# A change to a kernel

A Trainium2 kernel in Tile for eight cores. Each change is traced through the code before it is run; then its result is given, and at the end why.

## The inputs

From the reference program:

~~~python
kernel_name = 'mk_seq_preln_d1_jaxref_r8_ee496f'
~~~

The reference program's inputs, by name, type and shape, before any split over the cores:

~~~text
L0_attn_x: bfloat16 [1, 2048, 256]
L0_attn_Wq: bfloat16 [256, 256]
L0_attn_bq: bfloat16 [256]
L0_attn_Wk: bfloat16 [256, 64]
L0_attn_bk: bfloat16 [64]
L0_attn_Wv: bfloat16 [256, 64]
L0_attn_bv: bfloat16 [64]
L0_attn_Wo: bfloat16 [256, 256]
L0_attn_bo: bfloat16 [256]
L0_ffn_gate_w: bfloat16 [64, 256]
L0_ffn_experts_w1: bfloat16 [64, 176, 256]
L0_ffn_experts_w2: bfloat16 [64, 256, 176]
L0_ffn_shared_gate_up: bfloat16 [704, 256]
L0_ffn_shared_down: bfloat16 [256, 352]
~~~

## The kernel

This version passes the check below.

~~~python
import numpy as np
import ml_dtypes
import concourse.bass as bass
import concourse.tile as tile
from concourse import mybir
F32 = mybir.dt.float32
BF = mybir.dt.bfloat16
I32 = mybir.dt.int32
ACT = mybir.ActivationFunctionType
ALU = mybir.AluOpType
AX = mybir.AxisListType
NEG = -1.0e30
EPS = 1e-5
SHIFT = 66.0
SH = ("core_a", "core_b", "hbm")
def input_shard_spec():
    return {
        "L0_ffn_experts_w1": (SH, None, None),
        "L0_ffn_experts_w2": (SH, None, None),
    }
def _tables():
    freqs = 10000.0 ** (-(np.arange(0, 256, 2, dtype=np.float32) / np.float32(256)))
    freqs = freqs[:8].astype(np.float32)
    tab = np.zeros((8, 128, 514), np.float32)
    msk = np.zeros((8, 128, 384), np.float32)
    p = np.arange(128)
    d = p % 32
    isk = d >= 16
    m = (d % 16) // 2
    r = p % 32
    sgn = np.where(d % 2 == 0, -1.0, 1.0)
    for c in range(8):
        t = (8 * np.arange(256) + c).astype(np.float32)
        ang = (t[None, :] * freqs[m][:, None]).astype(np.float32)
        tab[c, :, 0:256] = np.where(isk[:, None], np.cos(ang), 1.0)
        tab[c, :, 256:512] = np.where(isk[:, None], np.sin(ang) * sgn[:, None], 0.0)
        tab[c, :, 512] = isk
        tab[c, :, 513] = d == 0
        ck = np.repeat(np.arange(8), 32)
        ik = np.tile(np.arange(32), 8)
        msk[c, :, 0:256] = np.where(
            (8 * ik + ck)[None, :] > (8 * r + c)[:, None], NEG, 0.0)
        ck = np.repeat(np.arange(8), 16)
        ik = np.tile(np.arange(16), 8)
        msk[c, :, 256:384] = np.where(
            ((8 * ik + ck)[None, :] > (8 * r + c)[:, None]) & (r < 16)[:, None], NEG, 0.0)
    fix = np.zeros((128, 128 + 128 + 64), np.float32)
    fix[:, 0:128] = np.eye(128)
    fix[:, 128:256] = (r[:, None] == (np.arange(128) % 32)[None, :])
    fix[:, 256:320] = (r[:, None] == (np.arange(64) % 16)[None, :])
    return tab, msk.astype(ml_dtypes.bfloat16), fix.astype(ml_dtypes.bfloat16)
SWAP = [i ^ 1 for i in range(32)]
SUMS = [16 + (i % 16) for i in range(32)]
CH = [128, 128, 96]
PIECES = [(0, 2), (2, 4), (4, 8), (8, 11)]
def kernel(tc, ins, outs):
    nc = tc.nc
    V, S, G, T, Y = nc.vector, nc.scalar, nc.gpsimd, nc.tensor, nc.sync
    x_in = ins["L0_attn_x"]
    out = outs[0]
    tab_np, msk_np, fix_np = _tables()
    tab_d = nc.inline_tensor(tab_np.reshape(1024, 514), name="tabs")
    msk_d = nc.inline_tensor(msk_np.reshape(1024, 384), name="masks")
    fix_d = nc.inline_tensor(fix_np, name="fixed")
    with tc.sbuf_pool(name="const", bufs=1) as cp, \
            tc.sbuf_pool(name="work", bufs=2) as wp, \
            tc.psum_pool(name="psS", bufs=2) as psS, \
            tc.psum_pool(name="psP", bufs=2) as psP, \
            tc.psum_pool(name="psY", bufs=1) as psY, \
            tc.psum_pool(name="psV", bufs=1) as psV:
        def big(dtype=F32, shape=(128, 2, 512)):
            return psS.tile(list(shape), dtype, name="S", tag="S")
        def ph_(dtype=F32, shape=(128, 512)):
            return psP.tile(list(shape), dtype, name="P", tag="P")
        def one(dtype=F32, shape=(128, 512)):
            return psP.tile(list(shape), dtype, name="M", tag="P")
        pid = Y.partition_id()
        xt = cp.tile([128, 2, 256], BF, name="xt")
        xv = x_in[0].rearrange("(a p c) h -> p a c h", a=2, p=128, c=8)
        Y.dma_start(out=xt[:].unsqueeze(2), in_=xv[:, :, bass.ds(pid, 1), :])
        wk0 = cp.tile([128, 2, 64], BF, name="wk0")
        wv0 = cp.tile([128, 2, 64], BF, name="wv0")
        wq0 = cp.tile([128, 2, 256], BF, name="wq0")
        fix = cp.tile([128, 320], BF, name="fix")
        S.dma_start(out=fix[:], in_=fix_d[:, :])
        S.dma_start(out=wk0[:], in_=ins["L0_attn_Wk"].rearrange("(k p) n -> p k n", p=128))
        S.dma_start(out=wv0[:], in_=ins["L0_attn_Wv"].rearrange("(k p) n -> p k n", p=128))
        S.dma_start(out=wq0[:], in_=ins["L0_attn_Wq"].rearrange("(k p) n -> p k n", p=128))
        tab = cp.tile([128, 514], F32, name="tab")
        Y.dma_start(out=tab[:], in_=tab_d[bass.ds(pid * 128, 128), :])
        msk = cp.tile([128, 384], BF, name="msk")
        Y.dma_start(out=msk[:], in_=msk_d[bass.ds(pid * 128, 128), :])
        w1r = cp.tile([128, 11, 256], BF, name="w1r", tag="R1")
        w1v = ins["L0_ffn_experts_w1"].rearrange("e i h -> (e i) h").rearrange("(p u) h -> p u h", u=11)
        Y.dma_start(out=w1r[:], in_=w1v)
        w2r = cp.tile([128, 2, 8, 176], BF, name="w2r", tag="R2")
        w2v = ins["L0_ffn_experts_w2"].rearrange("e (k p) i -> p k e i", p=128)
        for k in range(2):
            Y.dma_start(out=w2r[:, k], in_=w2v[:, k])
        wo = cp.tile([128, 4, 256], BF, name="wo")
        gwr = cp.tile([64, 256], BF, name="gwr")
        sur = cp.tile([128, 6, 256], BF, name="sur")
        sdr = cp.tile([128, 2, 352], BF, name="sdr")
        gu = ins["L0_ffn_shared_gate_up"]
        ident = fix[:, 0:128]
        oh1 = fix[:, 128:256]
        oh2 = fix[:, 256:320]
        wrm = cp.tile([128, 512], BF, name="wrm")
        V.memset(wrm[:], 0.0)
        wkv = cp.tile([128, 2, 4, 32], BF, name="wkv")
        wq = cp.tile([128, 2, 4, 4, 32], BF, name="wq")
        V.memset(wq[:], 0.0)
        bkv = cp.tile([128, 4, 32], BF, name="bkv")
        V.memset(bkv[:], 0.0)
        bq = cp.tile([128, 4, 4, 32], BF, name="bq")
        V.memset(bq[:], 0.0)
        ones = cp.tile([128, 256], BF, name="ones")
        V.memset(ones[:], 1.0)
        cst = cp.tile([128, 4], F32, name="cst")
        V.memset(cst[:, 0:1], 0.0)
        V.memset(cst[:, 1:2], -SHIFT)
        V.memset(cst[:, 2:4], -0.5)
        S.dma_start(out=bkv[0:1, :, 16:32], in_=ins["L0_attn_bk"].rearrange("(g d) -> g d", g=4).unsqueeze(0))
        S.dma_start(out=bkv[0:1, :, 0:16], in_=ins["L0_attn_bv"].rearrange("(g d) -> g d", g=4).unsqueeze(0))
        bqs = cp.tile([1, 256], BF, name="bqs")
        S.dma_start(out=bqs[:], in_=ins["L0_attn_bq"][:].unsqueeze(0))
        G.tensor_copy(out=bq[0:1, :, :, 16:32], in_=bqs[:].rearrange("o (g h d) -> o h g d", g=4, h=4))
        S.preload_act_table_set("exp_and_others")
        G.memset(wo[:], 0.0)
        V.tensor_copy(out=wkv[:, :, :, 0:16], in_=wv0[:].rearrange("p k (g d) -> p k g d", g=4))
        V.tensor_copy(out=wkv[:, :, :, 16:32], in_=wk0[:].rearrange("p k (g d) -> p k g d", g=4))
        for k in range(2):
            V.tensor_copy(out=wq[:, k, :, :, 16:32], in_=wq0[:, k, :].rearrange("p (g h d) -> p h g d", g=4, h=4))
        def warm(n):
            mw = big()[:, 0]
            for i in range(n):
                T.matmul(mw, lhsT=wrm[:, 0:128], rhs=wrm[:], start=True, stop=True)
        for g in range(4):
            Y.dma_start(out=wo[32 * g:32 * g + 16, :, :],
                        in_=ins["L0_attn_Wo"][64 * g:64 * g + 64, :].rearrange("(h d) n -> d h n", d=16))
        Y.dma_start(out=wo[16:32, 0, :], in_=ins["L0_attn_bo"][:].unsqueeze(0).broadcast_to([16, 256]))
        Y.dma_start(out=gwr[:], in_=ins["L0_ffn_gate_w"][:, :])
        for half in range(2):
            base = 352 * half
            Y.dma_start(out=sur[:, 3 * half:3 * half + 2, :],
                        in_=gu[base:base + 256, :].rearrange("(k p) h -> p k h", p=128))
            Y.dma_start(out=sur[0:96, 3 * half + 2, :], in_=gu[base + 256:base + 352, :])
        Y.dma_start(out=sdr[:], in_=ins["L0_ffn_shared_down"].rearrange("(k p) i -> p k i", p=128))
        esel = cp.tile([64, 64, 16], BF, name="esel")
        G.tensor_copy(out=esel[:], in_=ident[0:64, 0:64].unsqueeze(2).broadcast_to([64, 64, 16]))
        def layernorm(srcs, dsts, tag):
            n = len(srcs)
            st = wp.tile([128, n, 6], F32, name="lnst", tag=f"lnst{tag}")
            mv = wp.tile([128, n, 2], F32, name="lnmv", tag=f"lnmv{tag}")
            rs = wp.tile([128, 2, n], F32, name="lnrs", tag=f"lnrs{tag}")
            for i in range(n):
                V.bn_stats(out=st[:, i], in_=srcs[i])
            for i in range(n):
                V.bn_aggr(out=mv[:, i], in_=st[:, i])
            V.tensor_scalar_add(out=rs[:, 0], in0=mv[:, :, 1], scalar1=EPS)
            G.tensor_tensor(out=rs[:, 1], in0=rs[:, 0], in1=cst[:, 2:2 + n], op=ALU.pow)
            for i in range(n):
                V.tensor_scalar(out=dsts[i], in0=srcs[i], scalar1=mv[:, i, 0:1], scalar2=rs[:, 1, i:i + 1],
                                op0=ALU.subtract, op1=ALU.mult)
        groups = [list(range(8))]
        kvm = cp.tile([128, 256], BF, name="kvm")
        kva = cp.tile([128, 8, 256], BF, name="kva")
        wpk = cp.tile([128, 11, 512], BF, name="wpk")
        wall = [cp.tile([128, 8, 512 * (e - s)], BF, name=f"wall{s}") for s, e in PIECES]
        ym = [cp.tile([128, 256], BF, name=f"ym{a}") for a in range(2)]
        ya = [cp.tile([128, 8, 256], BF, name=f"ya{a}") for a in range(2)]
        NP = len(PIECES)
        with tc.collective(replica_groups=groups,
                           shared_outs=[kva[:]] + [w[:] for w in wall] + [y[:] for y in ya],
                           sems=3 + NP) as cc, tc.manual_schedule(engines={mybir.EngineType.PE}):
            if True:
                warm(18)
                xn = cp.tile([128, 2, 256], BF, name="xn", tag="XN")
                xT = cp.tile([128, 2, 256], BF, name="xT")
                layernorm([xt[:, 0, :], xt[:, 1, :]], [xn[:, 0, :], xn[:, 1, :]], "0")
                pt = one(BF, (128, 2, 2, 128))
                for a in range(2):
                    for k in range(2):
                        T.transpose(pt[:, k, a, :], xn[:, a, 128 * k:128 * k + 128], ident)
                V.tensor_copy(out=xT[:], in_=pt[:].rearrange("p k a t -> p k (a t)"))
                cosT, sinT = tab[:, 0:256], tab[:, 256:512]
                pkv = one(F32, (128, 256))[:]
                for k in range(2):
                    T.matmul(pkv, lhsT=wkv[:, k].rearrange("p g d -> p (g d)"), rhs=xT[:, k, :],
                             start=(k == 0), stop=False)
                T.matmul(pkv, lhsT=bkv[:].rearrange("p g d -> p (g d)"), rhs=ones[:], start=False, stop=True)
                t0 = wp.tile([128, 256], F32, name="t0", bufs=1)
                t1 = wp.tile([128, 256], F32, name="t1", bufs=1)
                V.stream_shuffle(out=t1[:], in_=pkv, mask=SWAP)
                V.tensor_tensor(out=t0[:], in0=pkv, in1=cosT, op=ALU.mult)
                V.tensor_tensor(out=t1[:], in0=t1[:], in1=sinT, op=ALU.mult)
                V.tensor_tensor(out=kvm[:], in0=t0[:], in1=t1[:], op=ALU.add)
                cc.remote_dma_broadcast_einops(kva[:], kvm[:], remote_sem=cc.sems[0],
                                               repeat="R p f -> S p R f")
                cc.wait_inc(cc.sems[0], 16, acquire=[kva[:]])
                q1 = cp.tile([128, 8, 4, 32], BF, name="q1")
                q2 = cp.tile([128, 8, 4, 32], BF, name="q2")
                def qproj(a):
                    pq = ph_()[:] if a == 0 else psY.tile([128, 512], F32, name="pq1", tag="Y")[:]
                    q0a = wp.tile([128, 4, 128], F32, name="q0a", tag="hb", bufs=2)
                    q0b = wp.tile([128, 4, 128], F32, name="q0b", tag="hb", bufs=2)
                    sl = slice(128 * a, 128 * a + 128)
                    pq3 = pq.rearrange("p (h t) -> p h t", h=4)
                    for h in range(4):
                        for k in range(2):
                            T.matmul(pq3[:, h, :], lhsT=wq[:, k, h].rearrange("p g d -> p (g d)"),
                                     rhs=xT[:, k, sl], start=(k == 0), stop=False)
                        T.matmul(pq3[:, h, :], lhsT=bq[:, h].rearrange("p g d -> p (g d)"),
                                 rhs=ones[:, 0:128], start=False, stop=True)
                    cosb = cosT[:, sl].unsqueeze(1).broadcast_to([128, 4, 128])
                    sinb = sinT[:, sl].unsqueeze(1).broadcast_to([128, 4, 128])
                    V.stream_shuffle(out=q0b[:].rearrange("p h t -> p (h t)"), in_=pq, mask=SWAP)
                    V.tensor_tensor(out=q0a[:], in0=pq3, in1=cosb, op=ALU.mult)
                    V.tensor_tensor(out=q0b[:], in0=q0b[:], in1=sinb, op=ALU.mult)
                    V.tensor_tensor(out=q1[:, 4 * a:4 * a + 4].rearrange("p b h i -> p h b i"),
                                    in0=q0a[:].rearrange("p h (b i) -> p h b i", b=4),
                                    in1=q0b[:].rearrange("p h (b i) -> p h b i", b=4), op=ALU.add)
                qproj(0)
                def w1t(o, u0, n):
                    for i in range(n):
                        for k in range(2):
                            T.transpose(o[:, i, 128 * k:128 * k + 128], w1r[:, u0 + i, 128 * k:128 * k + 128], ident)
                def w2t(o, u0, n):
                    for i in range(n):
                        for k in range(2):
                            T.transpose(o[:, i, 256 + 128 * k:384 + 128 * k],
                                        w2r[:, k].rearrange("p e (r u) -> p (e r) u", u=11)[:, :, u0 + i], ident)
                wA = big(BF, (128, 4, 512))
                w1t(wA, 0, 4)
                w2t(wA, 0, 4)
                S.copy(wpk[:, 0:2, :], wA[:, 0:2, :])
                S.copy(wpk[:, 2:4, :], wA[:, 2:4, :])
            def wsend(i):
                us, ue = PIECES[i]
                cc.remote_dma_broadcast_einops(wall[i][:], wpk[:, us:ue, :].rearrange("p u f -> p (u f)"),
                                               remote_sem=cc.sems[1 + i], repeat="R p f -> S p R f")
                cc.wait_inc(cc.sems[1 + i], 16, acquire=[wall[i][:]])
            def wlate(u0):
                n = min(2, 11 - u0)
                o = (psY if u0 % 4 == 0 else psV).tile([128, 2, 512], BF, name="wl", tag="Y" if u0 % 4 == 0 else "pv")
                w1t(o, u0, n)
                w2t(o, u0, n)
                S.copy(wpk[:, u0:u0 + n, :], o[:, 0:n, :])
            wsend(0)
            wsend(1)
            kau = cp.tile([128, 16, 8, 16], BF, name="kau")
            vau = cp.tile([128, 16, 4, 32], BF, name="vau")
            vre = cp.tile([128, 16, 8, 16], BF, name="vre", tag="R3")
            mpad = cp.tile([128, 8, 4, 32], BF, name="mpad")
            G.memset(mpad[:], 0.0)
            G.memset(vau[:], 1.0)
            kv5 = kva[:].rearrange("p c (j i) -> p j c i", i=16)
            p1n = {"n": 0, "y": False}
            def p1_step(b, g):
                ck, ni = (8, 32) if b == 0 else (1, 32 * b + 32)
                p1n["n"] += 1
                if p1n["n"] % 3 == 0 and p1n["y"]:
                    mb = psY.tile([128, 512], F32, name="mY", tag="Y")
                else:
                    mb = one()
                r = slice(32 * g, 32 * g + 32)
                o = mb[:, 0:ck * ni].rearrange("p (c i) -> p c i", c=ck)
                T.matmul(o, lhsT=q1[r, b].rearrange("p h i -> p (h i)"), rhs=kva[r, 0:ck, 0:ni],
                         start=True, stop=False)
                T.matmul(o[:, :, ni - 32:ni], lhsT=oh1[r, :],
                         rhs=msk[r, 0:32 * ck].rearrange("p (c i) -> p c i", c=ck),
                         start=False, stop=True)
                V.tensor_reduce(out=mpad[:, b, g, 0:1], in_=mb[:, 0:ck * ni], axis=AX.X, op=ALU.max, negate=True)
            def p1_fin(b):
                mt = one(BF, (128, 128))
                T.transpose(mt[:], mpad[:, b].rearrange("p g d -> p (g d)"), ident)
                V.tensor_tensor(out=q2[:, b], in0=mt[:].rearrange("p (h i) -> p h i", h=4),
                                in1=q1[:, b], op=ALU.add)
            def p1_steps(b):
                return [lambda g=g: p1_step(b, g) for g in range(4)] + [lambda: p1_fin(b)]
            on = cp.tile([128, 4, 256], BF, name="on")
            sr = cp.tile([128, 2, 4, 128], F32, name="sr", tag="R3")
            pvs = {}
            def qk(b, js, gp, bias):
                nj = 2 * b + 2
                s2 = big()
                pb = wp.tile([128, 2, 512], BF, name="pb", tag="pb", bufs=6)
                n = 0
                for jj, j in enumerate(js):
                    lh = j == nj - 1
                    w = 64 if lh else 128
                    for gg in range(2):
                        r = slice(64 * gp + 32 * gg, 64 * gp + 32 * gg + 32)
                        qs = q2[r, b, :, 16:32] if lh else q2[r, b]
                        T.matmul(s2[:, gg, 128 * jj:128 * jj + w].rearrange("p (h i) -> p h i", h=4),
                                 lhsT=kau[r, j].rearrange("p c i -> p (c i)"), rhs=qs,
                                 start=True, stop=(j < nj - 2))
                    if j >= nj - 2:
                        for gg in range(2):
                            r = slice(64 * gp + 32 * gg, 64 * gp + 32 * gg + 32)
                            o = s2[:, gg, 128 * jj:128 * jj + w]
                            o = o if lh else o.rearrange("p (h i) -> p h i", h=4)[:, :, 0:16]
                            rh = oh2[r, :] if lh else oh2[r, :].rearrange("p (h i) -> p h i", h=4)
                            T.matmul(o, lhsT=msk[r, 256:384], rhs=rh, start=False, stop=True)
                    n += w
                S.activation(pb[:, :, 0:n], s2[:, :, 0:n], ACT.Exp, bias=bias)
                return pb
            def pvmm(b, js, pbs):
                nj = 2 * b + 2
                if js[0] == 0:
                    pvs[b] = psV.tile([128, 256], F32, name="pv", tag="pv")
                pv = pvs[b][:, 0:128]
                for jj, j in enumerate(js):
                    lh = j == nj - 1
                    w = 64 if lh else 128
                    for g in range(4):
                        o = pv[32 * g:32 * g + 32, :]
                        o = o.rearrange("p (h i) -> p h i", h=4)[:, :, 16:32] if lh else o
                        rh = pbs[g // 2][:, g % 2, 128 * jj:128 * jj + w]
                        rh = rh.rearrange("p (h i) -> p h i", h=4) if lh else rh
                        T.matmul(o, lhsT=vau[:, j, g, :], rhs=rh, start=(j == 0), stop=lh,
                                 skip_group_check=True)
                if js[-1] == nj - 1:
                    bb = b % 4
                    pc = wp.tile([128, 128], F32, name="pvc")
                    V.tensor_copy(out=pc[:], in_=pv)
                    V.stream_shuffle(out=sr[:, 0, bb], in_=pc[:], mask=SUMS)
                    V.reciprocal(out=sr[:, 1, bb], in_=sr[:, 0, bb])
                    G.tensor_tensor(out=on[:, :, 32 * b:32 * b + 32], in0=pc[:].rearrange("p (h i) -> p h i", h=4),
                                    in1=sr[:, 1, bb].rearrange("p (h i) -> p h i", h=4), op=ALU.mult)
            x2 = cp.tile([128, 2, 256], F32, name="x2")
            xn2 = cp.tile([128, 2, 256], BF, name="xn2", tag="XN")
            xT2 = cp.tile([128, 2, 256], BF, name="xT2")
            cbs = cp.tile([128, 8, 256], BF, name="cbs")
            suT = cp.tile([128, 2, 704], BF, name="suT")
            sdT = cp.tile([128, 3, 256], BF, name="sdT")
            gT = cp.tile([128, 2, 64], BF, name="gT")
            def post(a, scale):
                sl = slice(128 * a, 128 * a + 128)
                pa = one(F32, (128, 256))[:]
                for h in range(4):
                    T.matmul(pa, lhsT=on[:, h, sl], rhs=wo[:, h, :], start=(h == 0), stop=(h == 3))
                V.tensor_tensor(out=x2[:, a, :], in0=pa, in1=xt[:, a, :], op=ALU.add)
                layernorm([x2[:, a, :]], [xn2[:, a, :]], f"p{a}")
                yield 2
                p2 = one(BF, (128, 2, 128))[:]
                for k in range(2):
                    T.transpose(p2[:, k, :], xn2[:, a, 128 * k:128 * k + 128], ident)
                V.tensor_copy(out=xT2[:, :, sl], in_=p2)
                yield 0
                pl = one(F32, (128, 64))[:]
                for k in range(2):
                    T.matmul(pl, lhsT=xT2[:, k, sl], rhs=gT[:, k, :], start=(k == 0), stop=(k == 1))
                lg = wp.tile([128, 64], F32, name="lg")
                V.tensor_copy(out=lg[:], in_=pl)
                t8 = wp.tile([128, 8], F32, name="t8")
                V.max(out=t8[:], in_=lg[:])
                nm = wp.tile([128, 1], F32, name="nm")
                V.tensor_scalar_mul(out=nm[:], in0=t8[:, 0:1], scalar1=-1.0)
                ex = wp.tile([128, 64], F32, name="ex")
                S.activation(ex[:], lg[:], ACT.Exp, bias=nm[:])
                cu = wp.tile([128, 64], F32, name="cu")
                sm = wp.tile([128, 2], F32, name="sm")
                V.scalar_tensor_tensor(out=cu[:], in0=lg[:], scalar=t8[:, 5:6], in1=ex[:],
                                       op0=ALU.is_ge, op1=ALU.mult, accum_out=sm[:, 0:1])
                V.reciprocal(out=sm[:, 1:2], in_=sm[:, 0:1])
                cb = wp.tile([128, 64], BF, name="cb")
                V.tensor_scalar(out=cb[:], in0=cu[:], scalar1=sm[:, 1:2], scalar2=scale, op0=ALU.mult, op1=ALU.mult)
                yield 2
                pc_ = one(BF, (128, 128))
                T.transpose(pc_[0:64, :], cb[:], ident)
                cT = wp.tile([64, 128], BF, name="cT")
                V.tensor_copy(out=cT[:], in_=pc_[0:64, :])
                yield 1
                for hf in range(2):
                    pc = one(F32, (128, 4, 128))
                    for g in range(4):
                        e0 = 8 * (4 * hf + g)
                        T.matmul(pc[:, g, :], lhsT=esel[:, e0:e0 + 8, :].rearrange("p e r -> p (e r)"), rhs=cT[:],
                                 start=True, stop=True)
                    V.tensor_copy(out=cbs[:, 4 * hf:4 * hf + 4, sl], in_=pc[:])
            def wsl(g, u):
                i = [k for k, (s, e) in enumerate(PIECES) if s <= u < e][0]
                o = 512 * (u - PIECES[i][0])
                return wall[i][:, g, o:o + 512]
            yps = [None, None]
            started = [False, False]
            def down(a, lhs, rhs, last=False):
                T.matmul(yps[a], lhsT=lhs, rhs=rhs, start=not started[a], stop=last, skip_group_check=True)
                started[a] = True
            def shared_up(a):
                sl = slice(128 * a, 128 * a + 128)
                hs = wp.tile([128, 3, 128], BF, name="hss", bufs=1)
                pg = [ph_()[:], ph_()[:]]
                for half in range(2):
                    for q in range(3):
                        n = CH[q]
                        o = 352 * half + 128 * q
                        for k in range(2):
                            T.matmul(pg[half][0:n, 128 * q:128 * q + 128], lhsT=suT[:, k, o:o + n],
                                     rhs=xT2[:, k, sl], start=(k == 0), stop=(k == 1))
                for (p, c0, c1) in ((128, 0, 256), (96, 256, 384)):
                    sg = wp.tile([128, 384], F32, name="sg", bufs=1)
                    h3 = hs[:].rearrange("p q t -> p (q t)")
                    if a == 0:
                        S.activation(sg[0:p, c0:c1], pg[0][0:p, c0:c1], ACT.Tanh, scale=0.5)
                        V.scalar_tensor_tensor(out=sg[0:p, c0:c1], in0=sg[0:p, c0:c1], scalar=1.0,
                                               in1=pg[0][0:p, c0:c1], op0=ALU.add, op1=ALU.mult)
                        V.tensor_tensor(out=h3[0:p, c0:c1], in0=sg[0:p, c0:c1], in1=pg[1][0:p, c0:c1], op=ALU.mult)
                    else:
                        S.activation(sg[0:p, c0:c1], pg[0][0:p, c0:c1], ACT.Silu)
                        V.scalar_tensor_tensor(out=h3[0:p, c0:c1], in0=sg[0:p, c0:c1], scalar=2.0,
                                               in1=pg[1][0:p, c0:c1], op0=ALU.mult, op1=ALU.mult)
                def fin():
                    for q in range(3):
                        n = CH[q]
                        down(a, hs[0:n, q, :], sdT[0:n, q, :])
                return fin
            def ffn_up(a, u, g0, ng, ph):
                sl = slice(128 * a, 128 * a + 128)
                ph3 = ph.rearrange("p (g t) -> p g t", g=ng)
                for i in range(ng):
                    w = wsl(g0 + i, u)
                    for k in range(2):
                        T.matmul(ph3[:, i, :], lhsT=w[:, 128 * k:128 * k + 128], rhs=xT2[:, k, sl],
                                 start=(k == 0), stop=(k == 1))
                if ng == 8:
                    hc = wp.tile([128, ng, 128], BF, name="hc8", tag="pb", bufs=6)
                    hd = wp.tile([128, ng, 128], BF, name="hd8", tag="pb", bufs=6)
                else:
                    hc = wp.tile([128, ng, 128], BF, name="hc", bufs=3)
                    hd = wp.tile([128, ng, 128], BF, name="hd", bufs=2)
                if a == 0:
                    hb = wp.tile([128, ng, 128], F32, name="hb", tag="hb", bufs=2)
                    S.activation(hb[:, 0:ng], ph3, ACT.Tanh, scale=0.5)
                    V.scalar_tensor_tensor(out=hd[:, 0:ng], in0=hb[:, 0:ng], scalar=1.0, in1=ph3,
                                           op0=ALU.add, op1=ALU.mult)
                else:
                    S.activation(hd[:, 0:ng], ph3, ACT.Silu)
                V.tensor_tensor(out=hc[:, 0:ng], in0=hd[:, 0:ng], in1=cbs[:, g0:g0 + ng, sl], op=ALU.mult)
                def fin(last=False):
                    for i in range(ng):
                        down(a, hc[:, i, :], wsl(g0 + i, u)[:, 256:512], last and i == ng - 1)
                return fin
            def keys(h, E):
                E.tensor_scalar(out=kau[:, 8 * h:8 * h + 8], in0=kv5[:, 8 * h:8 * h + 8], scalar1=tab[:, 512:513],
                                scalar2=tab[:, 513:514], op0=ALU.mult, op1=ALU.add)
            def vtrans(h):
                pv_ = ph_(BF, (128, 8, 128))[:]
                for j in range(8):
                    T.transpose(pv_[:, j, :], vre[:, 8 * h + j].rearrange("p c i -> p (c i)"), ident)
                V.tensor_copy(out=vau[:, 8 * h:8 * h + 8, :, 0:16],
                              in_=pv_.rearrange("p j (g d) -> p j g d", g=4)[:, :, :, 0:16])
            def shared_prep1():
                for k in range(2):
                    o_ = ph_(BF, (128, 1024))
                    for q in range(6):
                        n = CH[q % 3]
                        o = 352 * (q // 3) + 128 * (q % 3)
                        T.transpose(o_[:, o:o + n], sur[0:n, q, 128 * k:128 * k + 128], ident[0:n, 0:n])
                    S.copy(suT[:, k, :], o_[:, 0:704])
            def shared_prep2():
                o_ = ph_(BF, (128, 1024))
                for q in range(3):
                    n = CH[q]
                    for k in range(2):
                        T.transpose(o_[0:n, 256 * q + 128 * k:256 * q + 128 * k + 128],
                                    sdr[:, k, 128 * q:128 * q + n], ident)
                for k in range(2):
                    T.transpose(o_[:, 768 + 64 * k:832 + 64 * k], gwr[:, 128 * k:128 * k + 128], ident[0:64, 0:64])
                V.tensor_scalar_mul(out=sdT[:, 0:2, :], in0=o_[:, 0:512].rearrange("p (q n) -> p q n", q=2),
                                    scalar1=0.5)
                V.tensor_scalar_mul(out=sdT[0:96, 2, :], in0=o_[0:96, 512:768], scalar1=0.5)
                V.tensor_copy(out=gT[:], in_=o_[:, 768:896].rearrange("p (k n) -> p k n", k=2))
                G.tensor_scalar_mul(out=wo[:], in0=wo[:], scalar1=1.0 / 16.0)
            def wl(u0, send=None):
                wlate(u0)
                if send is not None:
                    wsend(send)
            wlate(4)
            wlate(6)
            wsend(2)
            f3 = p1_steps(3)
            f3[0]()
            f3[1]()
            keys(0, V)
            G.tensor_copy(out=vre[:, 0:8], in_=kv5[:, 0:8])
            keys(1, G)
            G.tensor_copy(out=vre[:, 8:16], in_=kv5[:, 8:16])
            wlate(8)
            f3[2]()
            f3[3]()
            wlate(10)
            wsend(3)
            f3[4]()
            qproj(1)
            p1n["y"] = True
            def pairs(bs):
                return [(b, list(range(j0, min(j0 + 4, 2 * b + 2)))) for b in bs for j0 in range(0, 2 * b + 2, 4)]
            work0, work1 = pairs((3, 2, 1, 0)), pairs((7, 6, 5, 4))
            work = work0 + work1
            ffn0 = [(u, 4 * h) for u in range(11) for h in range(2)]
            pend = []
            def ffn0_step():
                if ffn0:
                    u, g0 = ffn0.pop(0)
                    pend.append(ffn_up(0, u, g0, 4, ph_()[:]))
                if len(pend) > 2 or (pend and not ffn0):
                    pend.pop(0)()
            side, order = [], (2, 1, 0, 7, 6, 5, 4)
            fin = None
            need = {}
            for bb in order:
                st_ = p1_steps(bb)
                side.append(st_[0])
                if fin is not None:
                    side.append(fin[1])
                    need[fin[0]] = len(side)
                side += st_[1:4]
                fin = (bb, st_[4])
            side.append(fin[1])
            need[fin[0]] = len(side)
            sd = {"n": 0}
            def advance(upto):
                while sd["n"] < min(upto, len(side)):
                    side[sd["n"]]()
                    sd["n"] += 1
            gens = {}
            def start_post():
                p1n["y"] = False
                yps[0] = psY.tile([128, 256], F32, name="y0", tag="Y")[:]
                gens[0] = post(0, 0.5)
                next(gens[0])
            def step_post():
                next(gens[0], None)
            tasks = {0: [lambda: vtrans(0)], 9: [lambda: vtrans(1)], 10: [shared_prep1],
                     11: [shared_prep2], 15: [start_post], 18: [step_post], 19: [step_post], 22: [step_post],
                     23: [step_post], 24: [lambda: pend.append(shared_up(0))]}
            hist = []
            hold = 6
            hp = 0
            for i, (b, js) in enumerate(work):
                if js[0] == 0 and b in need:
                    advance(need[b])
                pbs = []
                for gp in range(2):
                    pbs.append(qk(b, js, gp, cst[:, 1:2]))
                    for f in tasks.get(hp, []):
                        f()
                    advance(sd["n"] + (2 if hp < 12 else 1))
                    if hp > 24 and len(ffn0) > hold:
                        ffn0_step()
                    hp += 1
                hist.append((b, js, pbs))
                if len(hist) > 1:
                    pvmm(*hist.pop(0))
            ffn0_step()
            while hist:
                pvmm(*hist.pop(0))
            ffn0_step()
            for n in post(1, 1.0):
                for _ in range(n):
                    ffn0_step()
            while ffn0 or pend:
                ffn0_step()
            yps[1] = psV.tile([128, 256], F32, name="y1", tag="pv")[:]
            ov = out[0].rearrange("(a p c) h -> p a c h", a=2, p=128, c=8)
            def send(a):
                V.tensor_tensor(out=ym[a][:], in0=yps[a], in1=x2[:, a, :], op=ALU.add)
                cc.remote_dma_broadcast_einops(ya[a][:], ym[a][:], remote_sem=cc.sems[1 + NP + a],
                                               repeat="R p f -> S p R f")
                cc.wait_inc(cc.sems[1 + NP + a], 16, acquire=[ya[a][:]])
                Y.dma_start(out=ov[:, a], in_=ya[a][:])
            send(0)
            pend.append(shared_up(1))
            for u in range(11):
                if u % 3 == 2:
                    for g0 in (0, 4):
                        pend.append(ffn_up(1, u, g0, 4, ph_()[:]))
                else:
                    pend.append(ffn_up(1, u, 0, 8, big()[:].rearrange("p a b -> p (a b)")))
                while len(pend) > 2:
                    pend.pop(0)()
            while pend:
                f = pend.pop(0)
                f(True) if not pend else f()
            send(1)
~~~

## The check

Each version is built for the chip and then run in the instruction-level simulator with its race detector on. The run must end, and the outputs must be finite and agree with the reference within bounds. A version can fail by a data race, a semaphore race, a deadlock, NaN or inf, wrong values, a read of memory that it has not written, or a refusal by the build. The simulator fills memory that was never written with NaN and refuses most reads of bytes that still belong to an earlier tile. Tile gives a tile its slot at its first write; tiles of one tag take their slots in the order in which the code first writes them, while other ready work may be reordered; a deadlock over slots is found when the kernel is built.

## Change 1, to the kernel above

~~~diff
--- before.py
+++ after.py
@@ -52,6 +52,8 @@
 SWAP = [i ^ 1 for i in range(32)]
 SUMS = [16 + (i % 16) for i in range(32)]
 CH = [128, 128, 96]
+BIG = 1.0e30
+ENGS = [mybir.EngineType.PE, mybir.EngineType.Activation, mybir.EngineType.DVE, mybir.EngineType.Pool]
 PIECES = [(0, 2), (2, 4), (4, 8), (8, 11)]
 def kernel(tc, ins, outs):
     nc = tc.nc
@@ -281,6 +283,8 @@
             on = cp.tile([128, 4, 256], BF, name="on")
             sr = cp.tile([128, 2, 4, 128], F32, name="sr", tag="R3")
             pvs = {}
+            ext = cp.tile([128, 2, 128], F32, name="ext")
+            G.memset(ext[:], 0.0)
             def qk(b, js, gp, bias):
                 nj = 2 * b + 2
                 s2 = big()
@@ -328,6 +332,82 @@
                     V.reciprocal(out=sr[:, 1, bb], in_=sr[:, 0, bb])
                     G.tensor_tensor(out=on[:, :, 32 * b:32 * b + 32], in0=pc[:].rearrange("p (h i) -> p h i", h=4),
                                     in1=sr[:, 1, bb].rearrange("p (h i) -> p h i", h=4), op=ALU.mult)
+                    G.tensor_tensor(out=ext[:], in0=ext[:], in1=sr[:, :, bb], op=ALU.add)
+            def flag():
+                em = wp.tile([128, 1], F32, name="em", bufs=1)
+                V.tensor_reduce(out=em[:], in_=ext[:].rearrange("p a f -> p (a f)"), axis=AX.X, op=ALU.max)
+                ok = wp.tile([128, 1], BF, name="ok", bufs=1)
+                V.tensor_scalar(out=ok[:], in0=em[:], scalar1=BIG, scalar2=None, op0=ALU.is_lt)
+                pf = one(F32, (128, 1))
+                T.matmul(pf[0:1, :], lhsT=ok[:], rhs=ones[:, 0:1], start=True, stop=True)
+                fi = wp.tile([1, 1], I32, name="fi", bufs=2)
+                V.tensor_scalar(out=fi[:], in0=pf[0:1, :], scalar1=127.5, scalar2=None, op0=ALU.is_lt)
+                return nc.values_load(
+                    fi[0:1, 0:1],
+                    skip_runtime_bounds_check_because="is_lt writes 0 or 1, and the value is only compared with 0")
+            def exact(b0, b1):
+                with tc.For_i(b0, b1, 1) as b:
+                    stg = wp.tile([128, 1024], BF, name="stg", tag="pb", bufs=6)
+                    qs, ks, kj, vj, qm = stg[:, 0:128], stg[:, 128:384], stg[:, 384:512], stg[:, 512:640], stg[:, 640:768]
+                    V.tensor_copy(out=qs, in_=q1[:, bass.ds(b, 1)].rearrange("p o h i -> p (o h i)"))
+                    mx = wp.tile([128, 2, 4], F32, name="mx", bufs=1)
+                    def rowmax(kb, slot, diag):
+                        V.tensor_copy(out=ks.rearrange("p (c i) -> p c i", c=8), in_=kva[:, :, bass.ds(kb * 32, 32)])
+                        for g in range(4):
+                            r = slice(32 * g, 32 * g + 32)
+                            mb = one()
+                            T.matmul(mb[:, 0:256], lhsT=qs[r], rhs=ks[r], start=True, stop=not diag)
+                            if diag:
+                                T.matmul(mb[:, 0:256], lhsT=oh1[r, :], rhs=msk[r, 0:256], start=False, stop=True)
+                            V.tensor_reduce(out=mx[:, slot, g:g + 1], in_=mb[:, 0:256], axis=AX.X, op=ALU.max)
+                    rowmax(b, 0, True)
+                    with tc.For_i(0, b, 1) as kb:
+                        rowmax(kb, 1, False)
+                        V.tensor_tensor(out=mx[:, 0], in0=mx[:, 0], in1=mx[:, 1], op=ALU.max)
+                    V.tensor_scalar_mul(out=mpad[:, 0, :, 0], in0=mx[:, 0], scalar1=-1.0)
+                    mt = one(BF, (128, 128))
+                    T.transpose(mt[:], mpad[:, 0].rearrange("p g d -> p (g d)"), ident)
+                    V.tensor_tensor(out=qm, in0=mt[:], in1=qs, op=ALU.add)
+                    pvt = psV.tile([128, 256], F32, name="pv", tag="pv")
+                    pv = pvt[:, 0:128]
+                    T.matmul(pv, lhsT=wrm[:, 0:128], rhs=wrm[:, 0:128], start=True, stop=False, skip_group_check=True)
+                    def keyblock(j, half):
+                        V.tensor_copy(out=kj, in_=kau[:, bass.ds(j, 1)].rearrange("p o c i -> p (o c i)"))
+                        V.tensor_copy(out=vj, in_=vau[:, bass.ds(j, 1)].rearrange("p o g d -> p (o g d)"))
+                        for gp in range(2):
+                            s2 = big()
+                            pb = wp.tile([128, 2, 512], BF, name="pb", tag="pb", bufs=6)
+                            for gg in range(2):
+                                r = slice(64 * gp + 32 * gg, 64 * gp + 32 * gg + 32)
+                                T.matmul(s2[:, gg, 0:128], lhsT=kj[r],
+                                         rhs=qm[r], start=True, stop=(half is None))
+                            if half is not None:
+                                for gg in range(2):
+                                    r = slice(64 * gp + 32 * gg, 64 * gp + 32 * gg + 32)
+                                    T.matmul(s2[:, gg, 0:128].rearrange("p (h i) -> p h i", h=4)[:, :, 16 * half:16 * half + 16],
+                                             lhsT=msk[r, 256:384],
+                                             rhs=oh2[r, :].rearrange("p (h i) -> p h i", h=4), start=False, stop=True)
+                            S.activation(pb[:, :, 0:128], s2[:, :, 0:128], ACT.Exp, bias=cst[:, 0:1])
+                            for gg in range(2):
+                                g = 2 * gp + gg
+                                o = pv[32 * g:32 * g + 32, :].rearrange("p (h i) -> p h i", h=4)
+                                rh = pb[:, gg, 0:128].rearrange("p (h i) -> p h i", h=4)
+                                c = slice(16 if half == 1 else 0, 32)
+                                T.matmul(o[:, :, c], lhsT=vj[:, 32 * g:32 * g + 32],
+                                         rhs=rh[:, :, c], start=False, stop=(half == 1), skip_group_check=True)
+                    with tc.For_i(0, b * 2, 1) as j:
+                        keyblock(j, None)
+                    keyblock(b * 2, 0)
+                    keyblock(b * 2 + 1, 1)
+                    pc = wp.tile([128, 128], F32, name="pvc")
+                    V.tensor_copy(out=pc[:], in_=pv)
+                    V.stream_shuffle(out=sr[:, 0, 0], in_=pc[:], mask=SUMS)
+                    V.reciprocal(out=sr[:, 1, 0], in_=sr[:, 0, 0])
+                    G.tensor_tensor(out=on[:, :, bass.ds(b * 32, 32)], in0=pc[:].rearrange("p (h i) -> p h i", h=4),
+                                    in1=sr[:, 1, 0].rearrange("p (h i) -> p h i", h=4), op=ALU.mult)
+            def guard(b0, b1):
+                with tc.If(flag() != 0):
+                    exact(b0, b1)
             x2 = cp.tile([128, 2, 256], F32, name="x2")
             xn2 = cp.tile([128, 2, 256], BF, name="xn2", tag="XN")
             xT2 = cp.tile([128, 2, 256], BF, name="xT2")
@@ -351,15 +431,15 @@
                 pl = one(F32, (128, 64))[:]
                 for k in range(2):
                     T.matmul(pl, lhsT=xT2[:, k, sl], rhs=gT[:, k, :], start=(k == 0), stop=(k == 1))
-                lg = wp.tile([128, 64], F32, name="lg")
+                lg = wp.tile([128, 64], F32, name="lg", bufs=1)
                 V.tensor_copy(out=lg[:], in_=pl)
                 t8 = wp.tile([128, 8], F32, name="t8")
                 V.max(out=t8[:], in_=lg[:])
                 nm = wp.tile([128, 1], F32, name="nm")
                 V.tensor_scalar_mul(out=nm[:], in0=t8[:, 0:1], scalar1=-1.0)
-                ex = wp.tile([128, 64], F32, name="ex")
+                ex = wp.tile([128, 64], F32, name="ex", bufs=1)
                 S.activation(ex[:], lg[:], ACT.Exp, bias=nm[:])
-                cu = wp.tile([128, 64], F32, name="cu")
+                cu = wp.tile([128, 64], F32, name="cu", bufs=1)
                 sm = wp.tile([128, 2], F32, name="sm")
                 V.scalar_tensor_tensor(out=cu[:], in0=lg[:], scalar=t8[:, 5:6], in1=ex[:],
                                        op0=ALU.is_ge, op1=ALU.mult, accum_out=sm[:, 0:1])
@@ -528,6 +608,7 @@
             gens = {}
             def start_post():
                 p1n["y"] = False
+                guard(1, 4)
                 yps[0] = psY.tile([128, 256], F32, name="y0", tag="Y")[:]
                 gens[0] = post(0, 0.5)
                 next(gens[0])
@@ -558,6 +639,7 @@
             while hist:
                 pvmm(*hist.pop(0))
             ffn0_step()
+            guard(4, 8)
             for n in post(1, 1.0):
                 for _ in range(n):
                     ffn0_step()
~~~

### Trace

1. Hunks in order.
 - Constants: `BIG` and `ENGS`; `ENGS` is named nowhere else.
 - `ext`, [128,2,128] F32 in `const`, zeroed by GpSimd.
 - In `pvmm`, one GpSimd add of `sr[:, :, bb]` into `ext`.
 - `flag`, `exact`, `guard`: tags `em`, `ok`, `fi`, `mx`; `stg` and `pb` in tag `pb`; `mb`, `mt`, `pf` in PSUM tag `P`; `s2` in `S`; `pvt` in `pv`; writes to `mpad[:,0]`, `sr[:, :,0]`, `on`.
 - In `post`: `lg`, `ex`, `cu` go to one buffer.
 - `guard(1, 4)` in `start_post`; `guard(4, 8)` before `post(1, 1.0)`.

2. Space in SBUF, bytes per partition, rounded up to 32.
 - `const`, inputs and setup: xt 1024, wk0 and wv0 512, wq0 1024, fix 640, tab 2080, msk 768, R1 5632, R2 5632, wo 2048, gwr 512, sur 3072, sdr 1408, wrm 1024, wkv 512, wq 2048, bkv 256, bq 1024, ones 512, cst 32, bqs 512, esel 2048. Sum 32320.
 - Next: XN 1024, xT 1024, kvm 512, kva 4096, wpk 11264, the four walls 90112, ym 1024, ya 8192. Running sum 149568.
 - Next: q1 and q2 4096, kau and vau 8192, R3 4096, mpad 2048, on 2048, x2 2048, xT2 1024, cbs 4096, suT 2816, sdT 1536, gT 256, ext 1024. Sum 182848.
 - `work`: layernorm tags 640, t0 and t1 2048, hb 4096, pb 12288, pvc 1024, lg/ex/cu 768, t8/nm/sm 192, cb 256, cT 512, hss 768, sg 1536, hc 3072, hd 2048, new em/ok/fi/mx 160. Sum 29408.
 - Total 212256. The Trainium skill (SBUF) gives about 208 KiB usable. There are about 600 bytes left; with the three tiles still doubled the total would be 213024, which is over. It fits, and the third-last hunk is what makes it fit.

3. Who writes what `ext` adds? `V.stream_shuffle(out=sr[:, 0, bb]...)` and `V.reciprocal(out=sr[:, 1, bb]...)` write both halves of index `bb` for 128 columns just before the add. Both operands are [128,2,128] F32 in SBUF, legal for GpSimd. `G.memset(ext[:], 0.0)` precedes. Does the extra reader of `sr` upset tag R3? `sr` is the last tile of R3, so nothing waits for its release.

4. The flag. `em` is the row maximum of 256 numbers, `ok` is 1 where it is below 1e30. `T.matmul(pf[0:1, :], lhsT=ok[:], rhs=ones[:, 0:1]...)` contracts 128 partitions into one number: 128.0 when all are fine, and 128 < 127.5 gives 0, so the branch is skipped. One overflowed row gives at most 127, so 1. A zero sum gives a reciprocal of inf, also caught. VectorE reads `pf` from PSUM and writes I32 to SBUF; legal. Only partition 0 of `pf` is read, and that is what was written.

5. Where does `guard(1, 4)` fall? Items of `work0`: b=3 two, b=2 two, b=1 one, b=0 one, hence hp 0 to 11. b=7 takes items 6 to 9; hp 15 is item 7, gp 1. After item 6, `pvmm(*hist.pop(0))` retired item 5, which is b=0. So b=3..0 are all in `ext` and `on`, and `pvs[7]` is first written only after item 7. The one `pv` slot is free for `pvt`.

6. Can the `pb` tag run out inside the branch? At hp 15 live tiles are two of item 6 and two of item 7: four. `stg` is the fifth and `pb` in `keyblock` the sixth. The second gp needs the slot of the first, whose last readers are the two PV matmuls issued inside the same gp pass. These wait on the activation and on the copy into `vj`, so the slot frees. `stg` is 1024 BF, 2048 bytes, the same as the tag. Six suffices exactly.

7. The other slots. `S` has two slots of two banks; one `s2` is live per pass and the Exp releases it. `P`: each `mb` is released by its reduce. At `guard(4, 8)`, `hist` is empty, so no `pb` or `pv` is held; `y0` sits in `psY`, which `exact` never touches. Pending `hc` tiles hold no PSUM. No cycle appears.

8. Is `mpad[:, 0]` still wanted by the first pass? `need[0]` forces `p1_fin(0)` before item 5, so its transpose precedes in program order, and Tile orders the rewrite. Columns 1..31 of each group stay zero from the memset; only column 0 is rewritten, so `mt` carries the negated maximum in row 32g, where `kau` holds 1.

9. Loops of `exact` by hand, b=1. `rowmax(b, 0, True)` gathers `kva[:, :, 32:64]` with the diagonal mask; the kb loop runs once, for kb=0. The j loop runs j=0,1; then halves j=2 and j=3. b=3: kb 0..2, j 0..5, halves 6 and 7. b=7: j 0..13, halves 14 and 15, the last of `kau`'s 16. All in range. Dynamic indices occur only in VectorE and GpSimd operands; the PE reads fixed slices of `stg`.

10. Accumulation in `pv`. The zero matmul with `start=True` covers 128 partitions and 128 columns, writing zeros and setting bits; later ones use `start=False` and add, as the Trainium skill (PSUM) states. Half 1 writes only i 16:32, and its unmasked i 0:16 columns in `s2` are read by the Exp but reach no PV matmul. In `s2`, gg 0 and gg 1 are different row tiles but have one bank each; in `rowmax` each g has its own `mb`. No two row tiles share a bank at once.

11. `lg`, `ex`, `cu` with one buffer: `post(0)` runs all its steps by hp 23, `post(1)` starts after the work loop. Each tile's last reader is inside its own pass. This costs waiting at most.

12. The `If` within `tc.collective` and manual PE order: the flag is computed per core, no remote broadcast or wait lies inside the branch, so cores may differ without losing a send. PE operations after the branch do not feed it: `ext` depends on PV matmuls issued earlier. How the builder treats a conditional in a manually ordered region, and the default engines of `nc.values_load`, are not visible in the printed lines.

13. Weighing. The two tight counts, 212256 of about 212800 bytes and six of six `pb` slots, both close. The riskiest new access is `stg` plus `pb` at hp 15, closed by the PV matmuls inside the same `keyblock` pass. On ordinary inputs the branch is skipped and the values equal those of the version before. What remains is a refusal by the builder over nested dynamic control flow, for which no line gives evidence. The forecast is a pass.

Verdict before the run: it passes the check (chance of passing: 75 in 100).

### Result

The version deadlocked.

~~~text
concourse.bass_interp.DeadlockException: Deadlock detected!
Tile stg_865 (needed by I-852, BassTileConditionalBlock from kernel.py::409) is waiting for a slot of tag 'pb' of pool 'work' (bufs=6); only 4 of that tag's slots are held (by pb_768, pb_783, pb_812, pb_827), but this control-flow block can't start until as many are free as its body uses.
If the tiles on a line above must be live at the same time, raise bufs= for their tag or give some of them another tag.
Core 0, ins I-1002, InstMatmult from kernel.py::422 deadlocked waiting for instruction I-999, InstTensorTensor from kernel.py::406 to complete in instruction I-1002
Core 0, ins I-1002, InstMatmult from kernel.py::422 deadlocked waiting for instruction I-852, BassTileConditionalBlock from kernel.py::409 to start in instruction I-1002
Core 0, ins I-1002, InstMatmult from kernel.py::422 deadlocked waiting for instruction I-913, InstMatmult from kernel.py::369 to start in instruction I-1002
Core 0, ins I-1003, InstMatmult from kernel.py::422 deadlocked waiting for instruction I-999, InstTensorTensor from kernel.py::406 to complete in instruction I-1003
Core 0, ins I-1003, InstMatmult from kernel.py::422 deadlocked waiting for instruction I-1002, InstMatmult from kernel.py::422 to start in instruction I-1003
Core 0, ins I-1003, InstMatmult from kernel.py::422 deadlocked waiting for instruction I-913, InstMatmult from kernel.py::369 to start in instruction I-1003
Core 0, ins I-1004, InstMatmult from kernel.py::422 deadlocked waiting for instruction I-1003, InstMatmult from kernel.py::422 to start in instruction I-1004
Core 0, ins I-1005, InstMatmult from kernel.py::422 deadlocked waiting for instruction I-999, Inst
~~~

## Trying a fix

The message says that the conditional block of line 409, `with tc.If(flag() != 0)`, cannot start: four of the six `pb` slots are held, and the block needs all the slots its body uses free beforehand. `guard(1, 4)` in `start_post` runs at hp 15, inside item 7. Two held tiles belong to item 6, in `hist`, and two to item 7; their PV matmuls come after the block in PE order. The body takes `stg` plus `keyblock` tiles, likely more than the two free slots. The matmul of line 422 in `post` waits behind it. The message is cut. A repair must run the guard with no `pb` tile held, after b=0 is in `on`, and before `pvs[7]` takes the one `pv` slot: between items 5 and 6, with `hist` drained. `guard(4, 8)` already follows such a drain.

~~~diff
--- before.py
+++ after.py
@@ -609,5 +609,4 @@
             def start_post():
                 p1n["y"] = False
-                guard(1, 4)
                 yps[0] = psY.tile([128, 256], F32, name="y0", tag="Y")[:]
                 gens[0] = post(0, 0.5)
@@ -622,4 +621,8 @@
             hp = 0
             for i, (b, js) in enumerate(work):
+                if i == len(work0):
+                    while hist:
+                        pvmm(*hist.pop(0))
+                    guard(1, 4)
                 if js[0] == 0 and b in need:
                     advance(need[b])
~~~

At the new place all six `pb` slots, both `S` and `P` slots and the `pv` slot can drain through work already issued, so the block can start. `p1_fin(0)` and both `vtrans` calls precede it, and `post(0)` still follows. SBUF use stays at 212256 bytes. The risk is how the seven body tiles of tag `pb` are counted, if reuse inside the body is ignored, or a fault in the dynamic loops that the deadlock hid. A pass is more likely. Chance of passing: 77 in 100.

The patched version passed the check.

The pass confirms that the moved guard clears the slot wait for the check; nothing was run on a chip. It shows neither the count the builder demands nor how the branch computes. The patch cures the fault and keeps both guards. It puts item 5's PV matmuls in front of item 6's `qk` instead of behind it. "A repair must run the guard with no `pb` tile held" is too strong: the message also names another tag for some of the tiles as a place to mend. It would have to fit in the roughly 600 bytes that are left or share a tag that exists.

## Why change 1 failed

Slots that come free by rotation inside the body do not help it start. `tc.manual_schedule` keeps PE in the written order, so readers written behind the branch cannot release anything for it. Before the change no control-flow block stood in the work loop, and each `pb` tile waited for one slot at its own first write.

On a chip. The build stops while the instructions are being ordered, so no program exists and nothing reaches a chip.

The trace in hindsight. Step 6 went wrong. It counted the live tiles correctly, then wrote "Six suffices exactly", letting the second `pb` take over the first one's slot while the body runs. That is ordinary rotation, while an `If` is scheduled as a discrete unit, which should have raised the question of its start.

What the code showed: `keyblock` is written three times with two `gp` passes each, so the body creates seven tiles of the tag with `stg`, while two slots are free. The patched version passes with the same seven in the body, so the body's rotation among six slots is accepted once none is held outside.

Step 12 also erred. "PE operations after the branch do not feed it" looked only at data; the `pvmm` calls of items 6 and 7 feed it by releasing slots. Step 7's "No cycle appears" and step 13's claim that the six `pb` slots close fall with it. The byte sum of step 2 holds.

To carry over. When an `If` is put amid manually ordered PE work, count for each tag whose tiles in its body are first written there what its body uses against the slots free at its start. The body may create more tiles than the tag has `bufs`, as the patched run shows, so the need is at most `bufs`. Take as held every tile whose last reader is PE work written after the branch, and do not count on rotation inside the body to let it start.
